# A change to a kernel

A Trainium2 kernel in raw Bass. Each change is traced through the code before it is run; then its result is given, and at the end why.

## The inputs

From the reference program:

~~~python
kernel_name = 'mk_sandwich_d1_jaxref_r4_3aec03'
~~~

The reference program's inputs, by name, type and shape:

~~~text
L0_attn_x: float32 [8, 512, 512]
L0_attn_W_DKV: float32 [512, 128]
L0_attn_b_DKV: float32 [128]
L0_attn_W_DQ: float32 [512, 128]
L0_attn_b_DQ: float32 [128]
L0_attn_W_UK: float32 [128, 512]
L0_attn_b_UK: float32 [512]
L0_attn_W_UV: float32 [128, 512]
L0_attn_b_UV: float32 [512]
L0_attn_W_UQ: float32 [128, 512]
L0_attn_b_UQ: float32 [512]
L0_attn_W_KR: float32 [512, 32]
L0_attn_b_KR: float32 [32]
L0_attn_W_QR: float32 [512, 32]
L0_attn_b_QR: float32 [32]
L0_attn_W_O: float32 [512, 512]
L0_attn_b_O: float32 [512]
L0_ffn_router_weight: float32 [16, 512]
L0_ffn_e_bias: float32 [16]
L0_ffn_w_up: float32 [16, 512, 256]
L0_ffn_w_down: float32 [16, 256, 512]
L0_ffn_shared_up: float32 [512, 1024]
L0_ffn_shared_down: float32 [1024, 512]
~~~

## The kernel

This version passes the check below. Parts that the changes do not touch are left out, as marked.

~~~python
from contextlib import ExitStack
import concourse.bass as bass
from concourse import mybir
F32 = mybir.dt.float32
F32R = mybir.dt.float32r
I32 = mybir.dt.int32
ALU = mybir.AluOpType
ACT = mybir.ActivationFunctionType
AX = mybir.AxisListType
P = 128
D = 512
B = 8
S = 512
T = B * S
NT = T // P
H = 16
HD = 32
LAT = 128
E = 16
FI = 256
SI = 1024
NTILE = (2 * T - E) // P + E
NROW = NTILE * P
EPS = 1e-5
SCALE = 1.0 / (HD ** 0.5)
class Plan:
    ENGINES = ("tensor", "vector", "scalar", "gpsimd", "sync")
    def __init__(self, new_sem):
        self.new_sem = new_sem
        self.queue = {e: [] for e in self.ENGINES}
        self.sem = {e: new_sem("s_" + e) for e in self.ENGINES}
        self.count = {e: 0 for e in self.ENGINES}
        self.dma_sem = {}
        self.dma_count = {}
        self.at = {}
    def op(self, engine, fn, waits=(), done=None):
        self.queue[engine].append((fn, tuple(waits), done is not None and (self.sem[engine], 1)))
        if done is not None:
            self.count[engine] += 1
            self.at[done] = (self.sem[engine], self.count[engine])
    def dma(self, engine, sem, copies, waits=(), done=None):
        if sem not in self.dma_sem:
            self.dma_sem[sem] = self.new_sem("d_" + sem)
            self.dma_count[sem] = 0
        for n, fn in enumerate(copies):
            self.queue[engine].append((fn, tuple(waits) if n == 0 else (), (self.dma_sem[sem], 16)))
            self.dma_count[sem] += 16
        if done is not None:
            self.at[done] = (self.dma_sem[sem], self.dma_count[sem])
    def last(self, name):
        out = []
        for e in ("tensor", "vector", "scalar", "gpsimd"):
            if self.count[e]:
                self.at[f"{name} {e}"] = (self.sem[e], self.count[e])
                out.append(f"{name} {e}")
        for s, c in self.dma_count.items():
            self.at[f"{name} {s}"] = (self.dma_sem[s], c)
            out.append(f"{name} {s}")
        return out
    def run(self, engine, eng):
        reached = {}
        for fn, waits, inc in self.queue[engine]:
# ... lines 63 to 70 left out
            if inc:
                ins.then_inc(*inc)
class Ring:
    def __init__(self, n):
        self.n, self.k, self.held = n, 0, [None] * n
    def next(self, reader):
        i = self.k % self.n
        self.k += 1
        before, self.held[i] = self.held[i], reader
        return i, before
class Carve:
    def __init__(self, room):
        self.room, self.at = room, 0
    def __call__(self, shape, dtype=F32):
# ... lines 85 to 89 left out
        if dtype != F32:
            a = a.bitcast(dtype)
        if len(shape) == 3:
            a = a.rearrange("p (a b) -> p a b", b=shape[2])
        if len(shape) == 4:
            a = a.rearrange("p (a b c) -> p a b c", b=shape[2], c=shape[3])
        return a
def placer(nc, stack, tag):
    n = [0]
    def place(shape, dtype=F32):
        n[0] += 1
        return stack.enter_context(nc.sbuf_tensor(f"{tag}{n[0]}", shape, dtype))[:]
    return place
def variance(pl, tag, mv, w, waits):
    pl.op("vector", lambda e: e.tensor_scalar(w[:, 0, :], mv[:, :, 1], EPS, None, ALU.add), waits, f"{tag} ve")
def root(pl, tag, w):
    pl.op("scalar", lambda e: e.activation(w[:, 1, :], w[:, 0, :], ACT.Sqrt), [f"{tag} ve"], f"{tag} sq")
def inverse_root(pl, tag, w):
    ve, s0, r0, t, r = (w[:, i, :] for i in range(5))
    pl.op("vector", lambda e: e.reciprocal(r0, s0), [f"{tag} sq"], f"{tag} r0")
    pl.op("vector", lambda e: e.tensor_tensor(t, r0, r0, ALU.mult), [f"{tag} r0"], f"{tag} t1")
    pl.op("vector", lambda e: e.tensor_tensor(t, t, ve, ALU.mult), [f"{tag} t1"], f"{tag} t2")
    pl.op("vector", lambda e: e.tensor_scalar(t, t, -0.5, 1.5, ALU.mult, ALU.add), [f"{tag} t2"], f"{tag} t3")
    pl.op("vector", lambda e: e.tensor_tensor(r, r0, t, ALU.mult), [f"{tag} t3"], f"{tag} rstd")
def offset(pl, tag, mv, w):
    pl.op("vector", lambda e: e.scalar_tensor_tensor(out=w[:, 3, :], in0=mv[:, :, 0], scalar=-1.0, in1=w[:, 4, :],
                                                     op0=ALU.mult, op1=ALU.mult), [f"{tag} rstd"], f"{tag} off")
def nested(pl, waits, engines):
    for n in engines:
        pl.queue[n].append((lambda e: e.nop(), tuple(waits), False))
def loader(pl):
    def raw(a):
        return a.bitcast(F32) if a.dtype == F32R else a
    def load(eng, sem, pairs, done, waits=()):
        pl.dma(eng, sem, [lambda e, o=o, i=i: e.dma_start(raw(o), raw(i)) for o, i in pairs], waits, done)
    return load
def program(nc, ins, out):
    x_d = ins["L0_attn_x"].rearrange("b (t p) d -> b p t d", p=P)
    out_d = out.rearrange("b s d -> (b s) d")
    dram = lambda n, shape: nc.dram_tensor(n, shape, F32).ap()
    x1_d, h_d, sh_d = (dram(n, [T, D]) for n in ("x1_scratch", "h_scratch", "sh_scratch"))
    yp_d = dram("yp_scratch", [NROW, D])
    hT_d = dram("hT_scratch", [B, P, 4, S])
    kq_d = dram("kq_scratch", [3, P, 4, S])
    with ExitStack() as ctx:
        pl = Plan(lambda name: ctx.enter_context(nc.semaphore(name)))
        sb = lambda n, s: ctx.enter_context(nc.sbuf_tensor(n, s, F32))
        ident = sb("ident", [P, P])
        lg = sb("lg", [P, NT, E])
        banks = [ctx.enter_context(nc.psum_tensor(f"bank{i}", [P, S], F32)) for i in range(8)]
        pl.dma("sync", "ident", [lambda e: e.dma_start(ident[:], ins["c_ident"])], done="ident")
        with ExitStack() as st:
            room = ffn_room(placer(nc, st, "f"))
        ahead = first_loads(pl, ins, room, hT_d)
        with ExitStack() as st:
            tail = attention(pl, ins, placer(nc, st, "a"), ahead, banks, ident, lg, x_d, x1_d, h_d, hT_d, kq_d)
        parts = feed_forward(pl, ins, room, banks, ident, lg, tail, out_d, h_d, hT_d, sh_d, yp_d)
        with ExitStack() as st:
            combine(pl, placer(nc, st, "c"), x1_d, yp_d, out_d, *parts)
        nested(pl, pl.last("end"), ["sync"])
        block = ctx.enter_context(nc.Block())
        @block.tensor
        def _(e):
            pl.run("tensor", e)
        @block.vector
        def _(e):
            pl.run("vector", e)
        @block.scalar
        def _(e):
            pl.run("scalar", e)
        @block.gpsimd
        def _(e):
            pl.run("gpsimd", e)
        @block.sync
        def _(e):
            pl.run("sync", e)
def attention(pl, ins, tile, ahead, banks, ident, lg, x_d, x1_d, h_d, hT_d, kq_d):
    NG = 4
    NU = B * NG
    NP = 8
    RS = 3
# ... lines 171 to 173 left out
    KR = tile([P, 2, 4, S], F32R)
    pt = tile([P, NP, S])
    QR = tile([P, 2, 2, S], F32R)
# ... lines 177 to 182 left out
    wdq = tile([P, 4, LAT])
    wr = tile([P, 4, 2 * HD])
    wuk = tile([P, D])
    wuq = tile([P, D])
    wuv = tile([P, D])
    wo = tile([P, 4, D])
    rwT = tile([P, 4, E])
    pe = tile([2 * HD, S])
    bdkv = tile([P, 1])
    bdq = tile([P, 1])
    br = tile([2 * HD, 1])
    buk = tile([P, NG])
    buq = tile([P, NG])
    buv = tile([P, NG])
    bo = tile([P, D])
    ones = tile([P, HD])
    stats = tile([P, 4, 6])
    mv = tile([P, 4, 2])
    rw = tile([P, 5, 4])
    nstats = tile([P, 2, 4, 6])
    nmv = tile([P, 2, 4, 2])
    nrw = tile([P, 2, 5, 4])
    ckv = tile([P, S])
    cq = tile([P, S])
    krq = tile([2 * HD, S])
    krx = tile([P, 2, S], F32R)
    mx = tile([P, 4, 4])
    ctxT = tile([P, NG, S])
    yb = tile([P, 4, D])
    xb = tile([P, 4, D])
    hs = tile([P, 4, S])
    SC, MX, MS, CT = banks[0:2], banks[2:5], banks[5:7], banks[7]
    ms, mxr, scr, ptr = Ring(2), Ring(3), Ring(2), Ring(NP)
    load = loader(pl)
    col = lambda name: ins[name].rearrange("(p o) -> p o", o=1)
    w4 = lambda n: ins[n].rearrange("(k p) n -> p k n", p=P)
    for i in range(4):
        load("sync", f"x{i}", [(xt[:, i, :], x_d[0, :, i, :])], f"x 0 {i}")
    load("scalar", "w1", [
        (wdkv[:], w4("L0_attn_W_DKV")), (wdq[:], w4("L0_attn_W_DQ")),
        (wr[:, :, 0:HD], w4("L0_attn_W_KR")), (wr[:, :, HD:], w4("L0_attn_W_QR")),
        (bdkv[:], col("L0_attn_b_DKV")), (bdq[:], col("L0_attn_b_DQ")),
        (br[0:HD, :], col("L0_attn_b_KR")), (br[HD:, :], col("L0_attn_b_QR")),
        (pe[0:HD, :], ins["c_pe"]), (pe[HD:, :], ins["c_pe"])], "w1")
    load("sync", "w2", [
        (wuk[:], ins["L0_attn_W_UK"]), (wuq[:], ins["L0_attn_W_UQ"]), (wuv[:], ins["L0_attn_W_UV"]),
        (buk[:], ins["L0_attn_b_UK"]), (buq[:], ins["L0_attn_b_UQ"]),
        (buv[:], ins["L0_attn_b_UV"]), (xb[0:4, :, :], ins["c_sel"])], "w2")
    load("sync", "w3", [(bo[:], ins["L0_attn_b_O"].partition_broadcast(P)),
                        (wo[:], w4("L0_attn_W_O")), (rwT[:], w4("c_rwT"))], "w3")
    pl.op("gpsimd", lambda e: e.memset(ones[:], 1.0), done="ones")
    for z in range(2):
        pl.op("vector", lambda e, z=z: e.tensor_copy(KR[64:68, z, :, :], xb[0:4, :, :]), ["w2"], f"KR sel {z}")
    def front_load(b):
        if b < B:
            load("sync", "x", [(xt[:], x_d[b])], f"x {b}", [f"xT {b - 1}"])
    def front_norm(b):
        t = f"n{b}"
        def stat(half):
            for i in (2 * half, 2 * half + 1):
                pl.op("vector", lambda e, i=i: e.bn_stats(stats[:, i, :], xt[:, i, :]), [f"x {b} {i}" if b == 0 else f"x {b}"],
                      f"{t} st{i}")
            for i in (2 * half, 2 * half + 1):
                pl.op("vector", lambda e, i=i: e.bn_aggr(mv[:, i, :], stats[:, i, :]), [f"{t} st{i}"], f"{t} mv{i}")
            if half:
                variance(pl, t, mv, rw, [f"{t} mv{i}" for i in range(4)])
        def apply(half):
            if half == 0:
                inverse_root(pl, t, rw)
                offset(pl, t, mv, rw)
            for i in (2 * half, 2 * half + 1):
                pl.op("scalar", lambda e, i=i: e.activation(xt[:, i, :], xt[:, i, :], ACT.Identity, bias=rw[:, 3, i:i + 1],
                                                            scale=rw[:, 4, i:i + 1]), [f"{t} off"], f"xn {b} {i}")
        return [lambda: stat(0), lambda: stat(1), lambda: root(pl, t, rw), lambda: apply(0), lambda: apply(1)]
    def front_transpose(b, k):
        ev = f"xnT {b} {k}"
        m, free = ms.next(ev)
        for i in range(4):
            pl.op("tensor", lambda e, i=i: e.transpose(MS[m][:, i * P:(i + 1) * P], xt[:, i, k * P:(k + 1) * P], ident[:]),
                  [free, f"xn {b} {i}", "ident"], f"xTp {b} {k}" if i == 3 else None)
        if k == 3:
            pl.at[f"xT {b}"] = pl.at[f"xTp {b} 3"]
        pl.op("scalar", lambda e: e.copy(xnT[:, k, :], MS[m][:]), [f"xTp {b} {k}", b and f"r {b - 1}" or None], ev)
    def front_proj(b, what):
        w, bias, dst = {"kv": (wdkv, bdkv, ckv), "q": (wdq, bdq, cq), "r": (wr, br, krq)}[what]
        n = 2 * HD if what == "r" else LAT
        ev = f"c{what} {b}"
        m, free = ms.next(ev)
        for k in range(4):
            pl.op("tensor", lambda e, k=k: e.matmul(MS[m][0:n, :], w[:, k, :], xnT[:, k, :], start=k == 0, stop=k == 3),
                  [free, f"xnT {b} {k}", "w1"], f"{what} {b}" if k == 3 else None)
        if what != "r":
            old = [f"U {NG * b - 1} mm", f"v {b - 1} mm"] if b else []
            pl.op("scalar", lambda e: e.activation(dst[:], MS[m][:], ACT.Identity, bias=bias[:]), [f"{what} {b}"] + old, ev)
            return
        pl.op("vector", lambda e: e.scalar_tensor_tensor(out=krq[:], in0=MS[m][0:n, :], scalar=bias[:], in1=pe[:],
                                                         op0=ALU.add, op1=ALU.mult),
              [f"r {b}", "w1", b and f"krl {b - 1}" or None], ev)
        z = b % 2
        used = [f"stack {NG * (b - 2) + 3}", f"KR {b - 2}"] if b >= 2 else []
        pl.op("vector", lambda e: e.tensor_copy(krx[0:64, z, :], krq[:]), [ev] + used, f"krh {b}")
        pl.op("vector", lambda e: e.tensor_tensor(krx[64:128, z, :], krq[:], krx[0:64, z, :], ALU.subtract),
              [f"krh {b}"], f"krl {b}")
        rep = lambda r, k: krx[r:r + HD, z, :].unsqueeze(1).broadcast_to([HD, k, S])
        load("sync", f"KR{z}", [(KR[0:HD, z, :, :], rep(0, 4)), (KR[HD:2 * HD, z, :, :], rep(64, 4)),
                                (QR[0:HD, z, :, :], rep(96, 2)), (QR[HD:2 * HD, z, :, :], rep(32, 2))], f"KR {b}",
             [f"krl {b}"] + ([f"sc {NG * (b - 2) + 3} 3 3"] if b >= 2 else []))
    def front_v(b, i):
        ev = f"v {b} {i}"
        m, free = ms.next(ev)
        mm = f"v {b} mm" if i == 3 else f"vm {b} {i}"
        pl.op("tensor", lambda e: e.matmul(MS[m][:], ckv[:, i * P:(i + 1) * P], wuv[:], start=True, stop=True),
              [free, f"ckv {b}", "w2"], mm)
        pl.op("scalar", lambda e: e.copy(v[:, b % 2, i, :], MS[m][:]),
              [mm] + ([f"pv {NG * (b - 2) + 3} 3"] if b >= 2 else []), ev)
    def stack(u):
        b, g, z = u // NG, u % NG, u % RS
        y = b % 2
        def half(n, what, w, c, bias):
            ev = f"{what}lo {u}"
            mm = f"U {u} mm" if what == "q" else f"Uk {u}"
            m, free = ms.next(ev)
            pl.op("tensor", lambda e: e.matmul(MS[m][:], w[:, g * P:(g + 1) * P], c[:], start=True, stop=True),
                  [free, f"ckv {b}", f"cq {b}", "w2"], mm)
            hi, lo = kq[:, 2 * n, :], kq[:, 2 * n + 1, :]
            pl.op("scalar", lambda e: e.activation(hi, MS[m][:], ACT.Identity, bias=bias[:, g:g + 1]),
                  [mm, u and f"kq {u - 1}" or None], f"{what}hi {u}")
            pl.op("vector", lambda e: e.scalar_tensor_tensor(
                out=lo, in0=MS[m][:], scalar=bias[:, g:g + 1], in1=hi, op0=ALU.add, op1=ALU.subtract),
                [f"{what}hi {u}"], ev)
        def send():
            free = [f"sc {u - RS} 3 3"] if u >= RS else []
            load("sync", f"kq{z}", [(kq_d[z], kq[:])], f"kq {u}", [f"klo {u}", f"qlo {u}", u >= RS and f"stack {u - RS}" or None])
            rep = lambda r: krx[r:r + HD, y, :].unsqueeze(1).broadcast_to([HD, 4, S])
            load("sync", f"st{z}", [(Kc[96:128, z, :, :], rep(0)), (Qc[96:128, z, :, :], rep(32))], f"rope {u}",
                 [f"krl {b}"] + free)
            part = lambda n: kq_d[z, :, n, :].rearrange("(j p) s -> p j s", j=4)
            load("sync", f"st{z}", [(t[HD * k:HD * k + HD, z, :, :], part(n)) for t, k, n in (
                (Kc, 0, 0), (Kc, 1, 0), (Kc, 2, 1), (Qc, 0, 2), (Qc, 1, 3), (Qc, 2, 2))], f"stack {u}", [f"kq {u}"] + free)
        return [lambda: half(0, "k", wuk, ckv, buk), lambda: half(1, "q", wuq, cq, buq), send]
    def top(u, j, i):
        z = u % RS
        m, free = mxr.next(f"mx {u} {j} {i}")
        pl.op("tensor", lambda e: e.matmul(MX[m][:], Qc[:, z, j, i * P:(i + 1) * P], Kc[:, z, j, :], start=True, stop=True),
              [free, f"stack {u}"], f"mxm {u} {j} {i}")
        pl.op("vector", lambda e: e.tensor_reduce(mx[:, i, j:j + 1], MX[m][:], AX.X, ALU.max),
              [f"mxm {u} {j} {i}", u and f"mtp {u - 1}" or None], f"mx {u} {j} {i}")
    def top_rows(u):
        b = u // NG
        m, free = ms.next(f"m {u}")
        for i in range(4):
            pl.op("tensor", lambda e, i=i: e.transpose(MS[m][0:4, i * P:(i + 1) * P], mx[:, i, :], ident[:]),
                  [free, f"mx {u} 3 3"], f"mtp {u}" if i == 3 else None)
        pl.op("scalar", lambda e: e.mul(QR[64:68, b % 2, u % 2, :], MS[m][0:4, :], -1.0),
              [f"mtp {u}", u >= 2 and f"sc {u - 2} 3 3" or None], f"m {u}")
# ... lines 338 to 341 left out
        last = f"sc {u} {i} {j}"
# ... lines 343 to 355 left out
    def values(u, i):
        b, g = u // NG, u % NG
        for j in range(4):
            h = 4 * g + j
            p = held[u, i, j]
            pl.op("tensor", lambda e, p=p, j=j, h=h: e.matmul(CT[HD * j:HD * j + HD, :], v[:, b % 2, i, h * HD:h * HD + HD],
                                                              pt[:, p, :], start=i == 0, stop=i == 3),
                  [f"ex {u} {i} {j}", f"v {b} {i}", u and f"ctxc {u - 1}" or None], f"pv {u} {i}" if j == 3 else None)
    def normalise(u):
        b, g = u // NG, u % NG
        def total():
            m, free = ms.next(f"rd {u}")
            for j in range(4):
                pl.op("tensor", lambda e, j=j: e.matmul(MS[m][HD * j:HD * j + HD, :], ones[:], acc[:, j, :], start=True, stop=True),
                      [free, f"ac {u} 3 {j}", "ones"], f"den {u}" if j == 3 else None)
            pl.op("scalar", lambda e: e.copy(rden, MS[m][:]), [f"den {u}", u and f"cx {u - 1}" or None], f"rd {u}")
        def part(n):
            cut = slice(n * P, (n + 1) * P)
            pl.op("vector", lambda e: e.reciprocal(rden[:, cut], rden[:, cut]), [f"rd {u}"], f"rden {u} {n}")
            if n == 3:
                pl.op("gpsimd", lambda e: e.tensor_tensor(ctxT[:, g, :], ctxT[:, g, :], rden, ALU.mult),
                      [f"ctxc {u}", f"rden {u} {n}"], f"cx {u}")
        return [total] + [lambda n=n: part(n) for n in range(4)]
    def keep(u):
        b, g = u // NG, u % NG
        pl.op("scalar", lambda e: e.copy(ctxT[:, g, :], CT[:]), [f"pv {u} 3", b and f"o {b - 1}" or None], f"ctxc {u}")
    def project(b, i):
        ev = f"y {b} {i}"
        m, free = ms.next(ev)
        mm = f"o {b}" if i == 3 else f"om {b} {i}"
        for g in range(NG):
            pl.op("tensor", lambda e, g=g: e.matmul(MS[m][:], ctxT[:, g, i * P:(i + 1) * P], wo[:, g, :],
                                                    start=g == 0, stop=g == 3),
                  [free, f"cx {NG * b + 3}", "w3"], mm if g == 3 else None)
        pl.op("vector", lambda e: e.tensor_tensor(yb[:, i, :], MS[m][:], bo[:], ALU.add),
              [mm, "bias"] + ([f"h2s {b - 1}", f"hTp {b - 1} 3"] if b else []), ev)
    x1v = x1_d.rearrange("(b t p) d -> b p t d", p=P, t=4)
    hv = h_d.rearrange("(b t p) d -> b p t d", p=P, t=4)
    def again(b):
        old = [f"x1s {b - 1}", f"h {b - 1} 3"] if b else ["KR sel 1"]
        load("sync", "x2", [(xb[:], x_d[b])], f"x2 {b}", old)
    def norm(b, part):
        def stat(half):
            tt = f"l{b} {part}"
            for i in (2 * half, 2 * half + 1):
                pl.op("vector", lambda e, i=i: e.bn_stats(nstats[:, part, i, :], (xb if part else yb)[:, i, :]),
                      [f"x1 {b} {i}" if part else f"y {b} {i}"], f"{tt} st{i}")
            for i in (2 * half, 2 * half + 1):
                pl.op("vector", lambda e, i=i: e.bn_aggr(nmv[:, part, i, :], nstats[:, part, i, :]), [f"{tt} st{i}"], f"{tt} mv{i}")
            if half:
                variance(pl, tt, nmv[:, part], nrw[:, part], [f"{tt} mv{i}" for i in range(4)])
        def apply(half):
            tt = f"l{b} {part}"
            if half == 0:
                inverse_root(pl, tt, nrw[:, part])
                offset(pl, tt, nmv[:, part], nrw[:, part])
            for i in (2 * half, 2 * half + 1):
                r, o = nrw[:, part, 4, i:i + 1], nrw[:, part, 3, i:i + 1]
                src = (xb if part else yb)[:, i, :]
                pl.op("scalar", lambda e, i=i, r=r, o=o, src=src: e.activation(yb[:, i, :], src, ACT.Identity, bias=o, scale=r),
                      [f"{tt} off", f"x1 {b} {i}" if part else f"l{b} 0 mv{i}"], f"h {b} {i}" if part else f"yn {b} {i}")
                if part == 0:
                    pl.op("gpsimd", lambda e, i=i: e.tensor_tensor(xb[:, i, :], yb[:, i, :], xb[:, i, :], ALU.add),
                          [f"yn {b} {i}", f"x2 {b}"], f"x1 {b} {i}")
            if half and part == 0:
                load("sync", "x1s", [(x1v[b], xb[:])], f"x1s {b}", [f"x1 {b} 3"])
            if half and part:
                load("sync", "h2s", [(hv[b], yb[:])], f"h2s {b}", [f"h {b} 3"])
        return [lambda: stat(0), lambda: stat(1), lambda: root(pl, f"l{b} {part}", nrw[:, part]), lambda: apply(0), lambda: apply(1)]
    def turn(b, k):
        ev = f"hT {b} {k}"
        m, free = ms.next(ev)
        for i in range(4):
            pl.op("tensor", lambda e, i=i: e.transpose(MS[m][:, i * P:(i + 1) * P], yb[:, i, k * P:(k + 1) * P], ident[:]),
                  [free, f"h {b} {i}"], f"hTp {b} {k}" if i == 3 else None)
        pl.op("scalar", lambda e: e.copy(hs[:, k, :], MS[m][:]),
              [f"hTp {b} {k}"] + ([f"lgm {b - 1}", f"hTs {b - 1}"] if b else []), ev)
        if k == 3:
            load("sync", "hTs", [(hT_d[b], hs[:])], f"hTs {b}", [ev])
    def route(b):
        m, free = ms.next(f"lg {b}")
        for i in range(4):
            for k in range(4):
                pl.op("tensor", lambda e, i=i, k=k: e.matmul(MS[m][:, i * E:(i + 1) * E], hs[:, k, i * P:(i + 1) * P],
                                                             rwT[:, k, :], start=k == 0, stop=k == 3),
                      [free, f"hT {b} {k}", "w3"], f"lgm {b}" if i == 3 and k == 3 else None)
        pl.op("vector", lambda e: e.tensor_copy(lg[:, 4 * b:4 * b + 4, :], MS[m][:, 0:4 * E].rearrange("p (t e) -> p t e", e=E)),
              [f"lgm {b}"], f"lg {b}")
    def after(b):
        return ([lambda i=i: project(b, i) for i in range(4)], norm(b, 0), norm(b, 1),
                [lambda k=k: turn(b, k) for k in range(4)] + [lambda: route(b)])
    def before(b):
        return ([lambda k=k: front_transpose(b, k) for k in range(4)],
                [lambda w=w: front_proj(b, w) for w in ("kv", "q", "r")], [lambda i=i: front_v(b, i) for i in range(4)])
    def mixed(a, b):
        out = []
        for i in range(max(len(a), len(b))):
            out += a[i:i + 1] + b[i:i + 1]
        return out
    for f in front_norm(0):
        f()
    for k in range(4):
        front_transpose(0, k)
    for w in ("kv", "q", "r"):
        front_proj(0, w)
    for f in stack(0) + stack(1):
        f()
    front_load(1)
    for i in range(4):
        front_v(0, i)
    m, free = ms.next("bias")
    for g in range(NG):
        pl.op("tensor", lambda e, g=g: e.matmul(MS[m][:], buv[:, g:g + 1].broadcast_to([P, P]), wo[:, g, :], start=g == 0, stop=g == 3),
              [free, "w2", "w3"], "bias mm" if g == 3 else None)
    pl.op("vector", lambda e: e.tensor_tensor(bo[:], bo[:], MS[m][:], ALU.add), ["bias mm"], "bias")
    for j in range(4):
        for i in range(4):
            top(0, j, i)
    top_rows(0)
    for f in front_norm(1):
        f()
    for u in range(NU):
        b, g = u // NG, u % NG
        if g == 0 and b:
            again(b - 1)
        if g == 2:
# ... lines 482 to 485 left out
        else:
            other = front_norm(b + 2) if b + 2 < B else []
        fill = mixed(normalise(u - 1) if u else [], (stack(u + 2) if u + 2 < NU else []) + other[0:1]) + (other[1:] + mine if g == 0 else mixed(mine, other[1:]))
        if u in ahead:
            ahead[u]()
        tops = [(j, i) for j in range(4) for i in range(4)] if u + 1 < NU else []
        nt = nf = 0
        for step in range(16):
            i, j = divmod(step, 4)
            scores(u, i, j)
            while nt < len(tops) and nt < (step + 1) * 16 // 14:
                top(u + 1, *tops[nt])
                nt += 1
            if j == 3 and i:
                values(u, i - 1)
            if step == 1 and u:
                values(u - 1, 3)
                keep(u - 1)
            if step == 14 and tops:
                top_rows(u + 1)
            while nf < len(fill) and step and nf * 15 < len(fill) * step:
                fill[nf]()
                nf += 1
# ... lines 509 to 512 left out
def ffn_room(tile):
    su = tile([P, 4, SI])
    hT = tile([P, 2, 4, S])
    sd = tile([P, 8, D])
    aT = tile([P, 8, S])
    ar = tile([P, 2, S])
    so = tile([P, 2, D])
    wup = tile([P, E, 4, FI])
    wdn = tile([P, E, 2, D])
    te = tile([1, NTILE + 1], I32)
    sl1 = tile([P, NT], I32)
    sl2 = tile([P, NT], I32)
    g1 = tile([P, NT])
    g2 = tile([P, NT])
    tok = tile([P, NT])
    row = tile([P, P])
    slots = [(tile([P, NT]), tile([P, NT])) for _ in range(2)]
    idx = tile([P, NTILE], I32)
    return su, hT, sd, aT, ar, so, wup, wdn, te, sl1, sl2, g1, g2, tok, row, slots, idx
def first_loads(pl, ins, room, hT_d):
    su, hT = room[0:2]
    load = loader(pl)
    return {
        4 * B - 3: lambda: load("sync", "su", [(su, ins["L0_ffn_shared_up"].rearrange("(k p) n -> p k n", p=P))], "su",
                                [f"r {B - 1}", f"xT {B - 1}"]),
        4 * B - 2: lambda: load("sync", "hT0", [(hT[:, 0, :, :], hT_d[0])], "hT2 0", [f"pv {4 * B - 5} 3", "hTs 0"]),
    }
def feed_forward(pl, ins, room, banks, ident, lg, tail, out_d, h_d, hT_d, sh_d, yp_d):
    NH = 2
    FIRST = 3
    LATER = 6
    ROOM = 13
    LAST = NTILE - 1
    su, hT, sd, aT, ar, so, wup, wdn, te, sl1, sl2, g1, g2, tok, row, slots, idx = room
    UP, DN, TR, T2 = banks[0:2], banks[2:4], (banks[4], banks[7]), banks[5:7]
    upr, dnr, arr, sor, htr = Ring(2), Ring(2), Ring(2), Ring(2), Ring(NH)
    load = loader(pl)
# ... lines 550 to 552 left out
    over = [f"lg {B - 1}", f"x1s {B - 1}", f"h2s {B - 1}", f"hTs {B - 1}"]
    slot = {}
    def fetch(b):
        if b < FIRST:
            slot[b], used = htr.next(f"up {b} 7")
            if b == 0:
                return
            load("sync", f"hT{slot[b]}", [(hT[:, slot[b], :, :], hT_d[b])], f"hT2 {b}",
                 [used or (f"pv {4 * B - 5} 3", last_values)[slot[b]], f"hTs {b}"])
    def shared(b, beside, take, rate=1):
        def step():
            for _ in range(rate):
                if beside:
                    beside.pop(0)()
        start = [last_values, f"ac {4 * B - 1} 3 3", f"ex {4 * B - 1} 3 3", f"mx {4 * B - 1} 3 3"] if b == 0 else []
        for i in range(8):
            m, free = upr.next(f"ar {b} {i}")
            for k in range(4):
                pl.op("tensor", lambda e, m=m, i=i, k=k: e.matmul(UP[m][:], su[:, k, i * P:(i + 1) * P], hT[:, slot[b], k, :],
                                                                  start=k == 0, stop=k == 3),
                      [free, f"hT2 {b}", "su"] + start, f"up {b} {i}" if k == 3 else None)
            r, used = arr.next(f"aT {b} {i}")
            pl.op("scalar", lambda e, m=m, r=r: e.activation(ar[:, r, :], UP[m][:], ACT.Relu),
                  [f"up {b} {i}", used] + start, f"ar {b} {i}")
            pl.op("scalar", lambda e, r=r, i=i: e.activation(aT[:, i, :], ar[:, r, :], ACT.Square),
                  [f"ar {b} {i}", b and f"dn {b - 1} 3" or None], f"aT {b} {i}")
            step()
        fetch(b + NH)
        for i in range(4):
            m, free = dnr.next(f"so {b} {i}")
            for k in range(8):
                pl.op("tensor", lambda e, m=m, i=i, k=k: e.matmul(DN[m][:], aT[:, k, i * P:(i + 1) * P], sd[:, k, :],
                                                                  start=k == 0, stop=k == 7),
                      [free, f"aT {b} {k}", "sd"], f"dn {b} {i}" if k == 7 else None)
            take(b, i, DN[m])
            step()
    def store(b, i, bank):
        r, used = sor.next(f"sos {b} {i}")
        pl.op("scalar", lambda e: e.copy(so[:, r, :], bank[:]), [f"dn {b} {i}", used], f"so {b} {i}")
        load("sync", f"sos{r}", [(shv[4 * b + i], so[:, r, :])], f"sos {b} {i}", [f"so {b} {i}"])
    w_in = lambda n, e_: ins[n][e_].rearrange("(k p) n -> p k n", p=P)
    fetch(0)
    load("sync", "sd", [(sd[:], ins["L0_ffn_shared_down"].rearrange("(k p) n -> p k n", p=P))], "sd", [last_scores])
    fetch(1)
    for f in tail[0:5]:
        f()
    early, late = choose(pl, ins, wdn[:, LATER:, :, :].rearrange("p e k n -> p (e k n)"), load, lg, TR, te, sl1, sl2, slots, g1, g2,
                         over)
    def prepare():
        load("sync", "wdn", [(wdn[:, e_, :, :], w_in("L0_ffn_w_down", e_)) for e_ in range(LATER)], "wdn first", over)
        load("sync", "tok", [(tok, ins["c_tok"]), (row, ins["c_row"].partition_broadcast(P))], "tok", over)
        early()
    beside = tail[5:] + [prepare]
    shared(0, beside, store, 2)
    load("sync", "wup", [(wup[:, e_, :, :], w_in("L0_ffn_w_up", e_)) for e_ in range(E)], "wup",
         [last_scores, f"stack {4 * B - 1}", f"cx {4 * B - 1}"])
    beside += [lambda: None] * (3 - len(beside)) + [late] + [lambda: None] * 5
    space = wdn[:, ROOM:, :, :].rearrange("p e k n -> p (e k n)")
    width = P + NTILE
    deep = 14
    made = []
    def spread(n):
        t, c = divmod(n, 2)
        q, w = slots[c]
        at = n % deep * width
        lhs, rhs = space[:, at:at + P], space[:, at + P:at + width]
        used = f"inv {n - deep}" if n >= deep else None
        pl.op("vector", lambda e: e.tensor_scalar(lhs, row, w[:, t:t + 1], None, ALU.is_equal), ["slots", "tok", used], f"one {n}")
        pl.op("vector", lambda e: e.tensor_scalar(rhs, row[:, 0:NTILE], q[:, t:t + 1], tok[:, t:t + 1], ALU.is_equal, ALU.mult),
              ["slots", "tok", used], f"two {n}")
        made.append(lambda: pl.op("tensor", lambda e: e.matmul(T2[0][:, 0:NTILE], lhs, rhs, start=n == 0, stop=n == 2 * NT - 1),
                                  [f"one {n}", f"two {n}"] + over, f"inv {n}"))
    def invert(first, last):
        for f in made:
            f()
        made.clear()
        for n in range(first, min(last, 2 * NT)):
            spread(n)
    beside += [lambda n=n: invert(n, n + deep // 2) for n in range(0, 2 * NT + deep // 2, deep // 2)]
    shared(1, beside, store)
    load("sync", "wdn2", [(wdn[:, e_, :, :], w_in("L0_ffn_w_down", e_)) for e_ in range(LATER, ROOM)], "wdn most", ["slots", "wdn first"])
    for b in range(2, FIRST):
        shared(b, beside, store)
    for f in beside:
        f()
    load("sync", "wdn3", [(wdn[:, e_, :, :], w_in("L0_ffn_w_down", e_)) for e_ in range(ROOM, E)], "wdn", [f"inv {2 * NT - 1}", "wdn most"])
    pl.op("vector", lambda e: e.tensor_copy(idx, T2[0][:, 0:NTILE]), [f"inv {2 * NT - 1}"], "idx")
    b = FIRST - 1
    experts(pl, ident, load, h_d, idx, ypv, wup, wdn, te, TR, T2, UP, DN, hT[:, 1], aT, ar, so, sor,
            ["idx", "up 1 7"], [f"ar {b} 7", f"aT {b} 7", f"dn {b} 3", f"so {b} 3"])
    load("sync", "hT0", [(hT[:, 0, :, :], hT_d[FIRST])], f"hT2 {FIRST}", [f"up {FIRST - 1} 7", f"hTs {FIRST}"])
    return load, FIRST, su, sd, hT, shv, hT_d, UP, DN, sl1, sl2, g1, g2
def choose(pl, ins, room, load, lg, TR, te, sl1, sl2, slots, g1, g2, over):
    n = [0]
    prev = list(over)
    def vec(fn, waits=(), done=None):
        name = done or f"choose {n[0]}"
        n[0] += 1
        pl.op("vector", fn, prev + list(waits), name)
        prev[:] = [name]
    room = Carve(room)
    tile = lambda name, shape, rows=P: room([rows] + shape)
    sc, s, msk, eq, oh1, oh2, A, cum, cu2, tmp = (tile(f"b{i}", [NT, E]) for i in range(10))
# ... lines 656 to 661 left out
    den = tile("den", [NT])
    whole = tile("whole", [NT]).bitcast(I32)
    nte = tile("nte", [2, E])
    cst = tile("cst", [E])
# ... lines 666 to 678 left out
    def early():
        pl.op("gpsimd", lambda e: e.memset(onesf[:], 1.0), over, "onesf")
        load("sync", "cc", [(eb[:], ins["L0_ffn_e_bias"].partition_broadcast(P)), (tri[:], ins["c_tri"]),
                            (cst[:], ins["c_desc"].partition_broadcast(P)),
                            (low[:], ins["c_low"].rearrange("a b -> (a b)").partition_broadcast(P).rearrange("p (a b) -> p a b", b=4)),
                            (upp[:], ins["c_upp"].rearrange("a b -> (a b)").partition_broadcast(P).rearrange("p (a b) -> p a b", b=4)),
# ... lines 685 to 725 left out
        vec(lambda e: e.tensor_tensor(A[:], oh1[:], oh2[:], ALU.add), done="A")
    def late():
        m0, m1 = 0, 1
        pl.op("tensor", lambda e: e.matmul(TR[m0][:], tri[:], flat(A), start=True, stop=True), ["A", "cc", f"ctxc {4 * B - 1}", f"mx {4 * B - 1} 3 3"], "prefix mm")
# ... lines 730 to 774 left out
    return early, late
def experts(pl, ident, load, h_d, idx, ypv, wup, wdn, te, TR, T2, UP, DN, ht, room, ar, yo, yor, start, before):
    htr = Ring(4)
    hTt = room[:, 3:5, :]
    aT = room[:, 5, :].rearrange("p (z f) -> p z f", z=2)
    av = ar[:, :, FI:]
    ar = ar[:, :, 0:FI]
    hbuf = {}
    def fetch(i):
        k, used = htr.next(f"eT {i}")
        hbuf[i] = k
        pl.dma("gpsimd", f"ht{k}", [
            lambda e: e.indirect_dma_start(ht[:, k, :], None, h_d, bass.IndirectOffsetOnAxis(idx[:, i:i + 1], 0))],
            [used] + (start if i < 4 else []), f"ht {i}")
# ... lines 789 to 793 left out
    def turn(i):
        z = i % 2
        for k in range(4):
            pl.op("tensor", lambda e, k=k: e.transpose(TR[z][:, k * P:(k + 1) * P], ht[:, hbuf[i], k * P:(k + 1) * P], ident[:]),
                  [f"ht {i}", f"hTt {i - 2}" if i >= 2 else "prefix"], f"eT {i}" if k == 3 else None)
        pl.op("scalar", lambda e: e.copy(hTt[:, z, :], TR[z][:]), [f"eT {i}"] + ([f"eu {i - 2}"] if i >= 2 else before), f"hTt {i}")
        if i + 4 < NTILE:
            fetch(i + 4)
    def up(i):
        z = i % 2
        def go(e, k):
            if k == 0:
                reg[i] = e.value_load(te[0:1, i:i + 1], min_val=0, max_val=(E - 1) * 4 * FI)
            return e.matmul(UP[z][:, 0:FI], hTt[:, z, k * P:(k + 1) * P], wu[:, bass.ds(reg[i] + k * FI, FI)],
                            start=k == 0, stop=k == 3)
# ... lines 809 to 815 left out
    def turn2(i):
        z = i % 2
        for k in range(2):
            pl.op("tensor", lambda e, k=k: e.transpose(T2[z][:, k * P:(k + 1) * P], av[:, z, k * P:(k + 1) * P], ident[:]),
                  [f"eav {i}", f"eaT {i - 2}" if i >= 2 else "idx"], f"eT2 {i}" if k == 1 else None)
        pl.op("vector", lambda e: e.tensor_copy(aT[:, z, :], T2[z][:, 0:FI]), [f"eT2 {i}", f"ed {i - 2}" if i >= 2 else None], f"eaT {i}")
    def down(i):
        z = i % 2
        for k in range(2):
            pl.op("tensor", lambda e, k=k: e.matmul(DN[z][:], aT[:, z, k * P:(k + 1) * P], wd[:, bass.ds(reg[i] + k * D, D)],
                                                    start=k == 0, stop=k == 1),
                  [f"eaT {i}", "wdn", f"yo {i - 2}" if i >= 2 else None], f"ed {i}" if k == 1 else None)
        r, used = yor.next(f"yps {i}")
        pl.op("scalar", lambda e: e.copy(yo[:, r, :], DN[z][:]), [f"ed {i}", used], f"yo {i}")
        load("sync", f"yps{r}", [(ypv[i], yo[:, r, :])], f"yps {i}", [f"yo {i}"])
# ... lines 831 to 839 left out
def combine(pl, tile, x1_d, yp_d, out_d, load, first, su, sd, hT, shv, hT_d, UP, DN, sl1, sl2, g1, g2):
    R = 8
    LAST = NTILE - 1
    over = [f"ed {LAST}", f"yps {LAST - 1}", f"yps {LAST}"]
# ... lines 844 to 848 left out
    ar = tile([P, 2, S])
    sq = tile([P, 2, S])
# ... lines 851 to 857 left out
    rw = tile([P, R, 5, 1])
# ... lines 859 to 863 left out
    before = {b: list(range(cuts[b - first], cuts[b - first + 1])) for b in range(first, B)}
# ... lines 865 to 868 left out
    def split(name, high, low, whole, waits):
        pl.op("scalar", lambda e: e.copy(high, whole), waits, f"{name} high")
        pl.op("vector", lambda e: e.tensor_tensor(low, whole, high, ALU.subtract), [f"{name} high"], f"{name} low")
    def split_h(b):
        for k in range(4):
            split(f"h{b} {k}", hTh[:, k, :], hTl[:, k, :], (raw if b > first else hT[:, 0])[:, k, :],
                  [f"hT2 {b}", f"up {b - 1} 7" if b > first else f"eu {LAST}"])
        if b + 1 < B:
            load("sync", "hT0", [(raw, hT_d[b + 1])], f"hT2 {b + 1}", [f"h{b} {k} low" for k in range(4)])
    def split_up(i):
        cut = slice(i * P, (i + 1) * P)
        split(f"su {i}", suh[:, :, cut], sul[:, :, cut], su[:, :, cut], ["su", f"eu {LAST}"])
    def split_down(k):
        split(f"sd {k}", sdh[:, k, :], sdl[:, k, :], sd[:, k, :], ["sd", f"eu {LAST}"])
    def gather(n):
        if n >= NT:
            return
        t, z = order[n], n % R
        old = over + ([f"cs {order[n - R]}"] if n >= R else [])
        for w, sl in ((ya, sl1), (yc, sl2)):
            pl.dma("gpsimd", f"cg{z}", [lambda e, w=w, sl=sl: e.indirect_dma_start(
                w[:, z, :], None, yp_d, bass.IndirectOffsetOnAxis(sl[:, t:t + 1], 0))], old, f"cg {t}")
        load("sync", f"cx{z}", [(x1[:, z, :], x1v[t])], f"cxl {t}", old)
        if t < early:
            load("sync", f"csh{z}", [(sh[:, z, :], shv[t])], f"csh {t}", old)
    def add(t, base, ready):
        z = place[t] % R
        for w, g, src, wait, name in ((ya, g1, base, [ready, f"cg {t}"], f"cf {t}"), (yc, g2, sh[:, z, :], [f"cf {t}"], f"cf2 {t}")):
            old = [f"cs {order[place[t] - R]}"] if place[t] >= R else over
            pl.op("vector", lambda e, w=w, g=g, src=src: e.scalar_tensor_tensor(
                out=sh[:, z, :], in0=w[:, z, :], scalar=g[:, t:t + 1], in1=src, op0=ALU.mult, op1=ALU.add), wait + old, name)
        pl.op("vector", lambda e: e.bn_stats(stats[:, z, :], sh[:, z, :]), [f"cf2 {t}"], f"cst {t}")
        pl.op("vector", lambda e: e.bn_aggr(mv[:, z, 0, :], stats[:, z, :]), [f"cst {t}"], f"cmv {t}")
        variance(pl, f"c{t}", mv[:, z], rw[:, z], [f"cmv {t}"])
    def scale(t):
        z = place[t] % R
        root(pl, f"c{t}", rw[:, z])
        inverse_root(pl, f"c{t}", rw[:, z])
        offset(pl, f"c{t}", mv[:, z], rw[:, z])
    def finish(t):
        z = place[t] % R
        pl.op("scalar", lambda e: e.activation(sh[:, z, :], sh[:, z, :], ACT.Identity, bias=rw[:, z, 3, 0:1], scale=rw[:, z, 4, 0:1]),
              [f"c{t} off"], f"cn {t}")
        pl.op("vector", lambda e: e.tensor_tensor(x1[:, z, :], x1[:, z, :], sh[:, z, :], ALU.add),
              [f"cn {t}", f"cxl {t}"], f"co {t}")
        load("sync", f"cs{z}", [(outv[t], x1[:, z, :])], f"cs {t}", [f"co {t}"])
        gather(place[t] + R)
    added, scaled = [], []
    def settle():
        for t in scaled:
            finish(t)
        scaled[:] = added
        for t in added:
            scale(t)
        added.clear()
    def products(bank, left, right, waits, done, turn):
        n = 0
        total = 3 * len(left)
        pairs = [(a, c, k) for a, c in ((0, 0), (0, 1), (1, 0)) for k in range(len(left))]
        for a, c, k in sorted(pairs, key=turn):
            pl.op("tensor", lambda e, a=a, c=c, k=k, n=n: e.matmul(bank[:], left[k][a], right[k][c], start=n == 0, stop=n == total - 1),
                  waits(a, c, k), done if n == total - 1 else None)
            n += 1
    def shared(b):
        side = list(before[b])
        for i in range(8):
            if b == first:
                if i + 1 < 8:
                    split_up(i + 1)
                split_down(i)
            m, free = upr.next(f"ar {b} {i}")
            cut = slice(i * P, (i + 1) * P)
            word = ("high", "low")
            products(UP[m], [(suh[:, k, cut], sul[:, k, cut]) for k in range(4)], [(hTh[:, k, :], hTl[:, k, :]) for k in range(4)],
                     lambda a, c, k: [free, f"su {i} {word[a]}", f"h{b} {k} {word[c]}"] + ([f"ear {LAST}", f"yo {LAST}"] if b == first else []),
                     f"up {b} {i}", lambda x: 0)
            r, used = arr.next(f"sq {b} {i}")
            pl.op("scalar", lambda e, m=m, r=r: e.activation(ar[:, r, :], UP[m][:], ACT.Relu), [f"up {b} {i}", used, f"ed {LAST}"], f"ar {b} {i}")
            old = [f"dn {b - 1} 3"] if b > first else []
            q = i % 2
            last = f"aT{b} {i - 2} low" if i >= 2 else b > first and f"aT{b - 1} {i + 6} low" or None
            pl.op("scalar", lambda e, r=r, i=i: e.activation(aTh[:, i, :], ar[:, r, :], ACT.Square), [f"ar {b} {i}"] + old, f"aT{b} {i} high")
            pl.op("scalar", lambda e, r=r, q=q: e.activation(sq[:, q, :], ar[:, r, :], ACT.Square), [f"ar {b} {i}", last], f"sq {b} {i}")
            pl.op("vector", lambda e, q=q, i=i: e.tensor_tensor(aTl[:, i, :], sq[:, q, :], aTh[:, i, :], ALU.subtract),
                  [f"sq {b} {i}", f"aT{b} {i} high"] + old, f"aT{b} {i} low")
            settle()
            if i % 2 and side:
                t = side.pop(0)
                add(t, sh[:, place[t] % R, :], f"csh {t}")
                added.append(t)
        if b + 1 < B:
            split_h(b + 1)
        for i in range(4):
            m, free = dnr.next(f"so {b} {i}")
            cut = slice(i * P, (i + 1) * P)
            products(DN[m], [(aTh[:, k, cut], aTl[:, k, cut]) for k in range(8)], [(sdh[:, k, :], sdl[:, k, :]) for k in range(8)],
                     lambda a, c, k: [free, f"aT{b} {k} {word[a]}", f"sd {k} {word[c]}"], f"dn {b} {i}", lambda x: x[2])
            settle()
            t = 4 * b + i
            z = place[t] % R
            pl.op("scalar", lambda e, m=m, z=z: e.copy(sh[:, z, :], DN[m][:]),
                  [f"dn {b} {i}"] + ([f"cs {order[place[t] - R]}"] if place[t] >= R else over), f"so {b} {i}")
            add(t, sh[:, z, :], f"so {b} {i}")
            added.append(t)
    for n in range(R):
        gather(n)
    split_up(0)
    split_h(first)
    for b in range(first, B):
        shared(b)
    settle()
    settle()
_INS = ["L0_attn_x", "L0_attn_W_DKV", "L0_attn_b_DKV", "L0_attn_W_DQ", "L0_attn_b_DQ", "L0_attn_W_UK", "L0_attn_b_UK",
        "L0_attn_W_UV", "L0_attn_b_UV", "L0_attn_W_UQ", "L0_attn_b_UQ", "L0_attn_W_KR", "L0_attn_b_KR", "L0_attn_W_QR",
        "L0_attn_b_QR", "L0_attn_W_O", "L0_attn_b_O", "L0_ffn_e_bias", "L0_ffn_w_up",
        "L0_ffn_w_down", "L0_ffn_shared_up", "L0_ffn_shared_down"]
def _constants():
    import math
    import numpy as np
    pos = np.arange(S, dtype=np.float32)[:, None]
    div = np.exp(np.arange(0, HD, 2, dtype=np.float32) * np.float32(-math.log(10000.0) / HD))
    pe = np.zeros((S, HD), np.float32)
    pe[:, 0::2] = np.sin(pos * div)
    pe[:, 1::2] = np.cos(pos * div)
# ... lines 993 to 1006 left out
def kernel(**inputs):
# ... lines 1008 to 1017 left out
    for n, a in given.items():
        arrays[f"in_{n}"] = a
        aps[n] = nc.dram_tensor(f"in_{n}", a.shape, mybir.dt.from_np(a.dtype), kind="ExternalInput").ap()
    out = nc.dram_tensor("out_0", (B, S, D), F32, kind="ExternalOutput").ap()
# ... lines 1022 to 1025 left out
~~~

## The check

Each version is built for the chip and then run in the instruction-level simulator with its race detector on. The run must end, and the outputs must be finite and agree with the reference within bounds. A version can fail by a data race, a semaphore race, a deadlock, NaN or inf, wrong values, a read of memory that it has not written, or a refusal by the build. The simulator fills memory that was never written with NaN and refuses most reads of bytes that still belong to an earlier tile.

## Change 1, to the kernel above

~~~diff
--- before.py
+++ after.py
@@ -111,6 +111,16 @@
     pl.op("vector", lambda e: e.tensor_tensor(t, t, ve, ALU.mult), [f"{tag} t1"], f"{tag} t2")
     pl.op("vector", lambda e: e.tensor_scalar(t, t, -0.5, 1.5, ALU.mult, ALU.add), [f"{tag} t2"], f"{tag} t3")
     pl.op("vector", lambda e: e.tensor_tensor(r, r0, t, ALU.mult), [f"{tag} t3"], f"{tag} rstd")
+def quick_root(pl, tag, w):
+    ve, t, r = w[:, 0, :], w[:, 1, :], w[:, 4, :]
+    pl.op("vector", lambda e: e.tensor_scalar(r.bitcast(I32), ve.bitcast(I32), -0.5, 1597463007.0, ALU.mult, ALU.add),
+          [f"{tag} ve"], f"{tag} y0")
+    for n in range(3):
+        pl.op("vector", lambda e: e.tensor_tensor(t, r, r, ALU.mult), [f"{tag} y{n}"], f"{tag} a{n}")
+        pl.op("vector", lambda e: e.scalar_tensor_tensor(out=t, in0=t, scalar=-0.5, in1=ve, op0=ALU.mult, op1=ALU.mult),
+              [f"{tag} a{n}"], f"{tag} b{n}")
+        pl.op("vector", lambda e: e.scalar_tensor_tensor(out=r, in0=t, scalar=1.5, in1=r, op0=ALU.add, op1=ALU.mult),
+              [f"{tag} b{n}"], f"{tag} rstd" if n == 2 else f"{tag} y{n + 1}")
 def offset(pl, tag, mv, w):
     pl.op("vector", lambda e: e.scalar_tensor_tensor(out=w[:, 3, :], in0=mv[:, :, 0], scalar=-1.0, in1=w[:, 4, :],
                                                      op0=ALU.mult, op1=ALU.mult), [f"{tag} rstd"], f"{tag} off")
@@ -137,7 +147,6 @@
         ident = sb("ident", [P, P])
         lg = sb("lg", [P, NT, E])
         banks = [ctx.enter_context(nc.psum_tensor(f"bank{i}", [P, S], F32)) for i in range(8)]
-        pl.dma("sync", "ident", [lambda e: e.dma_start(ident[:], ins["c_ident"])], done="ident")
         with ExitStack() as st:
             room = ffn_room(placer(nc, st, "f"))
         ahead = first_loads(pl, ins, room, hT_d)
@@ -218,12 +227,14 @@
     w4 = lambda n: ins[n].rearrange("(k p) n -> p k n", p=P)
     for i in range(4):
         load("sync", f"x{i}", [(xt[:, i, :], x_d[0, :, i, :])], f"x 0 {i}")
+    load("sync", "ident", [(ident[:], ins["c_ident"])], "ident")
     load("scalar", "w1", [
         (wdkv[:], w4("L0_attn_W_DKV")), (wdq[:], w4("L0_attn_W_DQ")),
-        (wr[:, :, 0:HD], w4("L0_attn_W_KR")), (wr[:, :, HD:], w4("L0_attn_W_QR")),
+        (wr[:, :, 0:HD], w4("L0_attn_W_KR")), (wr[:, :, HD:], w4("L0_attn_W_QR"))], "w1")
+    load("gpsimd", "w1b", [
         (bdkv[:], col("L0_attn_b_DKV")), (bdq[:], col("L0_attn_b_DQ")),
         (br[0:HD, :], col("L0_attn_b_KR")), (br[HD:, :], col("L0_attn_b_QR")),
-        (pe[0:HD, :], ins["c_pe"]), (pe[HD:, :], ins["c_pe"])], "w1")
+        (pe[0:HD, :], ins["c_pe"]), (pe[HD:, :], ins["c_pe"])], "w1b")
     load("sync", "w2", [
         (wuk[:], ins["L0_attn_W_UK"]), (wuq[:], ins["L0_attn_W_UQ"]), (wuv[:], ins["L0_attn_W_UV"]),
         (buk[:], ins["L0_attn_b_UK"]), (buq[:], ins["L0_attn_b_UQ"]),
@@ -231,8 +242,6 @@
     load("sync", "w3", [(bo[:], ins["L0_attn_b_O"].partition_broadcast(P)),
                         (wo[:], w4("L0_attn_W_O")), (rwT[:], w4("c_rwT"))], "w3")
     pl.op("gpsimd", lambda e: e.memset(ones[:], 1.0), done="ones")
-    for z in range(2):
-        pl.op("vector", lambda e, z=z: e.tensor_copy(KR[64:68, z, :, :], xb[0:4, :, :]), ["w2"], f"KR sel {z}")
     def front_load(b):
         if b < B:
             load("sync", "x", [(xt[:], x_d[b])], f"x {b}", [f"xT {b - 1}"])
@@ -248,12 +257,12 @@
                 variance(pl, t, mv, rw, [f"{t} mv{i}" for i in range(4)])
         def apply(half):
             if half == 0:
-                inverse_root(pl, t, rw)
+                quick_root(pl, t, rw)
                 offset(pl, t, mv, rw)
             for i in (2 * half, 2 * half + 1):
                 pl.op("scalar", lambda e, i=i: e.activation(xt[:, i, :], xt[:, i, :], ACT.Identity, bias=rw[:, 3, i:i + 1],
                                                             scale=rw[:, 4, i:i + 1]), [f"{t} off"], f"xn {b} {i}")
-        return [lambda: stat(0), lambda: stat(1), lambda: root(pl, t, rw), lambda: apply(0), lambda: apply(1)]
+        return [lambda: stat(0), lambda: stat(1), lambda: apply(0), lambda: apply(1)]
     def front_transpose(b, k):
         ev = f"xnT {b} {k}"
         m, free = ms.next(ev)
@@ -273,11 +282,11 @@
                   [free, f"xnT {b} {k}", "w1"], f"{what} {b}" if k == 3 else None)
         if what != "r":
             old = [f"U {NG * b - 1} mm", f"v {b - 1} mm"] if b else []
-            pl.op("scalar", lambda e: e.activation(dst[:], MS[m][:], ACT.Identity, bias=bias[:]), [f"{what} {b}"] + old, ev)
+            pl.op("scalar", lambda e: e.activation(dst[:], MS[m][:], ACT.Identity, bias=bias[:]), [f"{what} {b}", "w1b"] + old, ev)
             return
         pl.op("vector", lambda e: e.scalar_tensor_tensor(out=krq[:], in0=MS[m][0:n, :], scalar=bias[:], in1=pe[:],
                                                          op0=ALU.add, op1=ALU.mult),
-              [f"r {b}", "w1", b and f"krl {b - 1}" or None], ev)
+              [f"r {b}", "w1b", b and f"krl {b - 1}" or None], ev)
         z = b % 2
         used = [f"stack {NG * (b - 2) + 3}", f"KR {b - 2}"] if b >= 2 else []
         pl.op("vector", lambda e: e.tensor_copy(krx[0:64, z, :], krq[:]), [ev] + used, f"krh {b}")
@@ -407,7 +416,7 @@
         def apply(half):
             tt = f"l{b} {part}"
             if half == 0:
-                inverse_root(pl, tt, nrw[:, part])
+                quick_root(pl, tt, nrw[:, part])
                 offset(pl, tt, nmv[:, part], nrw[:, part])
             for i in (2 * half, 2 * half + 1):
                 r, o = nrw[:, part, 4, i:i + 1], nrw[:, part, 3, i:i + 1]
@@ -421,7 +430,7 @@
                 load("sync", "x1s", [(x1v[b], xb[:])], f"x1s {b}", [f"x1 {b} 3"])
             if half and part:
                 load("sync", "h2s", [(hv[b], yb[:])], f"h2s {b}", [f"h {b} 3"])
-        return [lambda: stat(0), lambda: stat(1), lambda: root(pl, f"l{b} {part}", nrw[:, part]), lambda: apply(0), lambda: apply(1)]
+        return [lambda: stat(0), lambda: stat(1), lambda: apply(0), lambda: apply(1)]
     def turn(b, k):
         ev = f"hT {b} {k}"
         m, free = ms.next(ev)
@@ -454,15 +463,19 @@
         return out
     for f in front_norm(0):
         f()
+    for z in range(2):
+        pl.op("vector", lambda e, z=z: e.tensor_copy(KR[64:68, z, :, :], xb[0:4, :, :]), ["w2"], f"KR sel {z}")
     for k in range(4):
         front_transpose(0, k)
     for w in ("kv", "q", "r"):
         front_proj(0, w)
-    for f in stack(0) + stack(1):
+    for f in stack(0):
         f()
     front_load(1)
     for i in range(4):
         front_v(0, i)
+    for f in stack(1):
+        f()
     m, free = ms.next("bias")
     for g in range(NG):
         pl.op("tensor", lambda e, g=g: e.matmul(MS[m][:], buv[:, g:g + 1].broadcast_to([P, P]), wo[:, g, :], start=g == 0, stop=g == 3),
@@ -606,7 +619,7 @@
     shared(0, beside, store, 2)
     load("sync", "wup", [(wup[:, e_, :, :], w_in("L0_ffn_w_up", e_)) for e_ in range(E)], "wup",
          [last_scores, f"stack {4 * B - 1}", f"cx {4 * B - 1}"])
-    beside += [lambda: None] * (3 - len(beside)) + [late] + [lambda: None] * 5
+    beside += [lambda: None] * (5 - len(beside)) + [late] + [lambda: None] * 5
     space = wdn[:, ROOM:, :, :].rearrange("p e k n -> p (e k n)")
     width = P + NTILE
     deep = 14
@@ -638,9 +651,9 @@
     load("sync", "wdn3", [(wdn[:, e_, :, :], w_in("L0_ffn_w_down", e_)) for e_ in range(ROOM, E)], "wdn", [f"inv {2 * NT - 1}", "wdn most"])
     pl.op("vector", lambda e: e.tensor_copy(idx, T2[0][:, 0:NTILE]), [f"inv {2 * NT - 1}"], "idx")
     b = FIRST - 1
+    load("sync", "hT0", [(hT[:, 0, :, :], hT_d[FIRST])], f"hT2 {FIRST}", [f"up {FIRST - 1} 7", f"hTs {FIRST}"])
     experts(pl, ident, load, h_d, idx, ypv, wup, wdn, te, TR, T2, UP, DN, hT[:, 1], aT, ar, so, sor,
             ["idx", "up 1 7"], [f"ar {b} 7", f"aT {b} 7", f"dn {b} 3", f"so {b} 3"])
-    load("sync", "hT0", [(hT[:, 0, :, :], hT_d[FIRST])], f"hT2 {FIRST}", [f"up {FIRST - 1} 7", f"hTs {FIRST}"])
     return load, FIRST, su, sd, hT, shv, hT_d, UP, DN, sl1, sl2, g1, g2
 def choose(pl, ins, room, load, lg, TR, te, sl1, sl2, slots, g1, g2, over):
     n = [0]
~~~

### Trace

**Step 1. The diff, hunk by hunk.**
- `quick_root` is added: vector ops on `w` rows 0, 1 and 4, with int32 views of rows 0 and 4.
- The `ident` DMA moves into `attention`, behind the four `x0..x3` loads on sync.
- `w1` is cut to four copies (64 counts). A new semaphore `w1b` on the gpsimd queue carries six copies (96 counts) for `bdkv, bdq, br, pe`.
- The two `KR sel` copies move from the start of the vector queue to after `front_norm(0)`.
- `front_norm` and `norm` use `quick_root` and drop the `root` entry. Each list shrinks from 5 entries to 4.
- `front_proj` readers wait on `w1b`.
- `stack(1)` moves after `front_load(1)` and `front_v(0, i)`.
- The padding before `late` changes from 3 to 5.
- The `hT0` load for batch 3 moves ahead of `experts`.

**Step 2. Arithmetic of `quick_root`.** The first op computes `bits(ve) * -0.5 + 1597463007.0` and writes int32 into `r`. The constant is 0x5f3759df. The Trainium skill (VectorE) says integers are converted to fp32 and are exact only below 2^24. Near 1.6e9 an fp32 step is 64 to 128, so the seed shifts by about 1e-5 relative, against an inherent error of some 3.4%. For ve = 1.0, bits are 1065353216. Half is 532676608, and the difference 1064786399 reads as about 0.966. One trip: `t = r*r` = 0.933, `t = t*-0.5*ve` = -0.467, `r = (t+1.5)*r` = 0.998. The next error is about 4e-6, and the third is below fp32 rounding. `ve` includes EPS, so it is positive. The signs and the result are correct.

**Step 3. Operand legality.** `w[:, 0, :]` and `w[:, 4, :]` are `[128, 4]` SBUF views. The bitcast keeps 4-byte elements and alignment. Each `scalar_tensor_tensor` has two SBUF inputs starting at partition 0, hence the same quadrant. `out` equals `in0` or `in1` element for element. Nothing shown forbids float immediates on int32.

**Step 4. Event names in `quick_root`.** For n = 0 it waits `y0` and gives `a0, b0, y1`. For n = 1 it gives `y2`, and n = 2 ends in `rstd`. `offset` waits on `rstd`. Every read after write on vector carries a wait. The lambdas do not capture the changing `n`. `f"{tag} sq"` is no longer produced in attention, and the only printed waiter is `inverse_root`, which attention no longer calls. `combine` still calls `root` first.

**Step 5. The wait removed with `root`.** The old chain reached row 4 only after `sq`, a scalar event that follows the previous batch's scalar reads of rows 3 and 4. Can `y0` now overwrite row 4 while scalar still reads it?
Front norm, b = 1: `bn_stats` waits `x 1`. That load waits `xT 0`, which is `xTp 0 3`; the transposes behind it wait on `xn 0 0..3`, the scalar reads. The same holds for b = 7 through `xT 6`. `y0` waits `ve`, which waits the `mv` events, so the order survives.

**Step 6. The same question for `nrw`.** Part 0, batch b: `bn_stats` waits `y b i`. That op waits `h2s {b-1}`, whose DMA waits `h {b-1} 3`, later on scalar's FIFO than every `yn {b-1} i`. So `nrw[:, 0]` is free. Part 1: stats wait `x1 b i`, which needs `yn b i`, which needs `l{b} 0 off`, which follows `y b i` and hence `h2s {b-1}`. All `h {b-1}` reads of `nrw[:, 1]` have completed. Row 1 no longer has a scalar user, and row 0 has vector users only.

**Step 7. `w1b`.** The biases and `pe` are read by the `ckv`/`cq` activation, now waiting `w1b`, and by the `krq` op, which waits `w1b` and `r b`. The projection matmuls read only `wdkv, wdq, wr` and keep `w1`, whose four copies cover exactly those. Each wait is for the full sum, 64 or 96, so partial increments from several DMAs cannot satisfy it early.

**Step 8. `ident`.** `front_transpose` waits `ident`, and the event name is unchanged. Does any later transpose lack the wait? `turn` waits on `h b i`, which descends from batch 0's products on tensor. The load has landed by then.

**Step 9. `KR sel`.** It reads `xb[0:4]` after `w2`. Score matmuls are partly left out, but `KR 0` waits `krl 0`, a vector event now still behind both `KR sel` ops. `again(0)`, which overwrites `xb`, waits `KR sel 1`. Vector meets `x 0 i` first and then `w2`; neither load depends on vector.

**Step 10. `stack(1)` later.** The `ms` ring is advanced in emission order on all engines, so `free` for `stack(1)` now names `front_v` events, emitted earlier. Sync order is send 0, `x 1` (waits `xT 0`, already emitted), send 1. `kq` is overwritten only after `kq 0`. Batch 1's `ckv` write waits `U 3 mm` and `v 0 mm`. There is no cycle.

**Step 11. Shorter lists.** `fill` slices `other[0:1]` and `other[1:]` accept four entries. Each norm's entries stay in order. The choice of `mine` and the making of `tail` are left out. However `tail[0:5]` cuts the list, each entry's predecessors precede it, so its waits still point backwards.

**Step 12. `late` and the inverts.** `shared(0)` takes up to 24 entries. If it empties `beside`, the new list is 5 + 1 + 5 + 11 = 22. `shared(1)` takes 12, namely 5 blanks, `late`, 5 blanks and `invert(0, 7)`; `shared(2)` takes the other 10, and the leftover loop would catch any remainder. `spread` waits `slots`, and `wdn3` waits `inv 63`. `wdn2`, emitted after `shared(1)`, also waits `slots`, and `late` lies before it.

**Step 13. `hT0` ahead of `experts`.** Slot 0 holds batches 0 and 2. The load waits `up 2 7`, its last reader, and `hTs 3`. `experts` receives `hT[:, 1]`, not slot 0. Tensor reaches `up 2 7` before expert work, so blocking sync there closes no loop, and semaphore `hT0` keeps its order.

**Step 14. Weighing.** No fault emerges. The riskiest new access is `y0` writing row 4 without the scalar wait. `[f"xT {b - 1}"]` on the `x` load and `h2s {b - 1}` on the `y` op close it. What remains uncertain is the int32 conversion and the unprinted lines that divide the shorter lists. The forecast is a pass.

Verdict before the run: it passes the check (chance of passing: 84 in 100).

### Result

The version failed with a data race.

~~~text
RaceCondition: Single-core race (core 0)
WRITE(c7) without proper synchronization with prior op READ(f6) that updates d_yps0 to 640, but this WRITE only waited on d_yps0 >= 624. The prior op is SDMA packets on HWDGE queue of SP (qSPDynamicHW) engines 0,1,2,3,4,5,6,7,8,9,10,11,12,13,14,15 (#511 on engine 0).
Prior Instruction I-19867 :  SP DMACopy wait:S[s_scalar]>=1178 out=[dt.float32@yp_scratch_set+5111808:[[512, 128], [1, 512]]] in=[dt.float32@f6_set:[[1024, 128], [1, 512]]] queue=qSPDynamicHW mode=Copy oob_is_err=True cce_op=AluOpType.bypass single_packet=False ant_dge_precooked=True  update:S[d_yps0]+=16
Current Instruction I-16896 : ACT Activation out=[dt.float32@c7_set:[[1024, 128], [1, 512]]] in=[dt.float32@c6_set:[[1024, 128], [1, 512]], 0, 1, 0] func=ActivationFunctionType.Square  update:S[s_scalar]++1
~~~

## Trying a fix

The message says that the last write-back, `yps 78`, still reads slot 0 of `so` (f6) while scalar writes `sq` (c7), which takes over those bytes. Offset 5111808 is 78 * 65536, so the tile is `LAST`; 640 is the 40th copy on `d_yps0`, and 624 comes from `yo 78` waiting for `yps 76`. The `sq` op waits only for `ar` and `last`; its products reach `yo 78`, not `yps 78`. Before the change, `hT2 3` stood behind `yps 78` in the SP rings, where a later write follows an earlier read, and `split_h(first)` waited for it. Moving that load ahead of `experts` removed this order. Scalar must have `yps 78` and, for slot 1, `yps 77` before the aliased writes. `over` names both; in `split_h(first)` it covers everything the old load ordered.

~~~diff
--- before.py
+++ after.py
@@ -886,5 +886,5 @@
         for k in range(4):
             split(f"h{b} {k}", hTh[:, k, :], hTl[:, k, :], (raw if b > first else hT[:, 0])[:, k, :],
-                  [f"hT2 {b}", f"up {b - 1} 7" if b > first else f"eu {LAST}"])
+                  [f"hT2 {b}", f"up {b - 1} 7" if b > first else f"eu {LAST}"] + ([] if b > first else over))
         if b + 1 < B:
             load("sync", "hT0", [(raw, hT_d[b + 1])], f"hT2 {b + 1}", [f"h{b} {k} low" for k in range(4)])
~~~

Scalar now waits for both last `yps` stores in `h3 0 high`, ahead of every `ar`, `aTh` and `sq` write, and vector follows through the `high` events. Both stores depend on `yo` ops earlier on scalar, and their sync entries precede those of `combine`, so no loop closes. No space or count changes. What remains is a second hidden fault in `combine` or a value out of bounds after `quick_root`; both look unlikely. Chance of passing: 89 in 100.

The patched version passed the check.

The run confirms that ordering scalar behind `over` in `split_h(first)` removes the race; the patched version was not run on a chip. It cures the fault but adds more order than needed: `h3 0 high` and the products after it now await the last `yps` stores, although in the printed message it is the `sq` write that needs them. The `hT0` load itself stays ahead of `experts`. That `yps 77` matters for slot 1 rests on a likely exact overlay, since lines of `combine` are left out, and no run tests it alone.

## Why change 1 failed

The rule is from the Trainium skill's DMA page: within one queue of one engine, a later descriptor's completion guarantees that earlier ones have finished reading. Both transfers span 128 partitions and so use all 16 engines. Before the change, that rule and the load's place on sync protected the reused `so` bytes without any wait for the stores. A finished `yo` copy does not show that the store has read its result.

On a chip `sq` could overwrite bytes still being stored to `yp_d`; whether the timing hits is not run.

The trace in hindsight. Step 13 went wrong. It asked only who last read the load's destination, "The load waits `up 2 7`, its last reader", and whether sync could block. It assumed that the load's old place protected nothing else.

The printed code invited the question: `over` names `yps {LAST}`, and the `sh` copies and `add` take it, but the `sq` op does not. The placer reuses the SBUF of the closed `f` stack, so an overlay by `sq` had to be suspected.

Step 14 consequently named `y0` as the riskiest access and never visited `combine`. Step 12's counts (22 entries, 12 taken, then 10) hold given its premise that `shared(0)` empties the list. The patched version passed, so no second fault showed.

To carry over. When a DMA load is moved ahead of stores on the same queue, list every op downstream of its completion event and check whether any overwrites a buffer those stores read, relying only on the load having been queued after them.
